# A change to a kernel

A Trainium2 kernel in raw Bass. Each change is traced through the code before it is run; then its result is given, and at the end why.

## The inputs

From the reference program:

~~~python
kernel_name = 'mk_audio_tower_d1_tok_audfeat768_r4_405c2b'
~~~

The reference program's inputs, by name, type and shape:

~~~text
x: float32 [4, 1024, 192]
L0_tok_w_dw: float32 [192, 1, 7]
L0_tok_b_dw: float32 [192]
L0_tok_w_pw: float32 [192, 192, 1]
L0_tok_b_pw: float32 [192]
L0_tok_gamma: float32 [192]
L0_tok_beta: float32 [192]
L0_attn_Wq: float32 [192, 192]
L0_attn_Wk: float32 [192, 192]
L0_attn_Wv: float32 [192, 192]
L0_attn_Wo: float32 [192, 192]
L0_ffn_Wg: float32 [192, 8]
L0_ffn_bg: float32 [8]
L0_ffn_W1: float32 [8, 192, 768]
L0_ffn_b1: float32 [8, 768]
L0_ffn_W2: float32 [8, 768, 192]
L0_ffn_b2: float32 [8, 192]
L0_ffn_Wv: float32 [192]
L0_ffn_bv: float32 []
L0_ffn_Wm: float32 [192]
L0_ffn_bm: float32 []
L0_ffn_Wo: float32 [2, 192]
L0_ffn_bo: float32 [192]
L0_ffn_bk_scale: float32 []
~~~

## The kernel

This version passes the check below. Parts that the changes do not touch are left out, as marked.

~~~python
from contextlib import ExitStack
import concourse.bass as bass
from concourse import mybir
P = 128
F32 = mybir.dt.float32
I32 = mybir.dt.int32
BF16 = mybir.dt.bfloat16
ALU = mybir.AluOpType
ACT = mybir.ActivationFunctionType
AX = mybir.AxisListType.X
B, S, D = 4, 1024, 192
DC = D // 2
DL = D - 128
TAPS = 7
HALO = TAPS // 2
N = S // 2
NT = N // P
TT = B * NT
NC = D // 2 + 1
# ... lines 20 to 22 left out
HEADS, HD = 12, 16
QUAD = 32
# ... lines 25 to 27 left out
PARTS = 3
Q_PART = ((0,), (1,), (2,), (0, 1))
K_PART = ((0, 1), (0, 1), (0, 1), (2,))
FOUR = len(Q_PART)
STACK_LOADS = 2 * FOUR
# ... lines 33 to 35 left out
GROUPS = [pair_units(0, g) for g in range(HG)]
for g in range(HG):
    GROUPS += [[(j, tuple(range(4 * g, 4 * g + 4)))] for j in (3, 2)] + [pair_units(1, g)]
UNITS = [unit for group in GROUPS for unit in group]
NU = len(UNITS)
LAST_OF_HEADS = [max(n for n, (j, heads) in enumerate(UNITS) if heads[0] // 4 == g) for g in range(HG)]
E, HID = 8, 768
# ... lines 43 to 50 left out
CH = N // LCH
GR = 4
SL = LCH // GR
# ... lines 54 to 62 left out
class Steps:
    def __init__(self, eng, sem):
        self.eng, self.sem, self.count = eng, sem, 0
# ... lines 66 to 69 left out
    def settle(self, but=0):
        self.eng.wait_ge(self.sem, self.count - but)
# ... lines 72 to 74 left out
def ahead(eng, sem, value):
    if not (isinstance(value, int) and value <= 0):
        eng.wait_ge(sem, value)
def build(nc, t):
    with ExitStack() as ctx:
        def sb(name, shape, dt=F32):
            return ctx.enter_context(nc.sbuf_tensor(name, shape, dt))
        def sem(name):
            return ctx.enter_context(nc.semaphore(name))
        ring = [ctx.enter_context(nc.psum_tensor(f"ring{i}", [P, 2, 512], F32)) for i in range(2)]
# ... lines 85 to 92 left out
        ring4 = [r[:, :, :].rearrange("p a (b n) -> p (a b) n", b=2) for r in ring]
        wdw = sb("wdw", [P, 2, TAPS])
        vec2 = sb("vec2", [P, 2, 2])
        wpw = sb("wpw", [P, 2, D])
# ... lines 97 to 99 left out
        wq = sb("wq", [P, 2, D])
        wk = sb("wk", [P, 2, D])
        wv = sb("wv", [P, 2, D])
        wo = sb("wo", [P, 2, D])
        ident = sb("ident", [P, P])
# ... lines 105 to 114 left out
        w1a = sb("w1a", [P, E * HID])
# ... lines 116 to 119 left out
        at = 2 * NF * N
        xin = w2[:, at:at + 2 * (S + 2 * HALO)].rearrange("p (c n) -> p c n", c=2)
        at += 2 * (S + 2 * HALO)
# ... lines 123 to 126 left out
        assert at <= E * HC * D
# ... lines 128 to 131 left out
        def rows_of(h):
            return slice(DL * h, DL * h + DL)
        w1b_area = sb("w1b", [P, E * HID])
        w1b = w1b_area[:, 0:E * HID // 2]
        stacks = w1b_area[:].bitcast(BF16).rearrange("p (s h n) -> p s h n", s=2, h=HEADS)
        q_stack, k_stack = stacks[:, 0, :, :], stacks[:, 1, :, :]
# ... lines 138 to 142 left out
        wide = sb("wide", [P, 2 * S])
        conv = wide[:, 0:S].rearrange("p (h n) -> p h n", h=2)
        conv_s = wide[:, S:S + N]
# ... lines 146 to 148 left out
        y = sb("y", [P, NT, D])
        xn = sb("xn", [P, NT, D])
        xnT_area = sb("xnT", [P, 2 * N])
        x2T_area = sb("x2T", [P, 2 * N])
# ... lines 153 to 162 stand in the diff
            return ap[DL * h:DL * h + DL, N:PACKED]
# ... lines 164 to 173 stand in the diff
        taps = probs[:, 0:TAPS * P].rearrange("p (k c) -> p k c", k=TAPS)
# ... lines 175 to 180 stand in the diff
        projected = att_all[:, 0:2, 0:2 * D].rearrange("p a (i d) -> p a i d", i=2)
        oT = sb("oT", [P, HG, N])
        rden = sb("rden", [P, 2, 2 * HEADS])
        h_all = sb("h_all", [P, TT, D])
# ... lines 185 to 189 left out
        nz = sb("nz", [P, NT])
# ... lines 191 to 208 left out
        xs = [probs[:, 2 * P * i:2 * P * i + 2 * P] for i in range(2)]
        at = 2 * 2 * P
        ys = [probs[:, at + (D + 1) * i:at + (D + 1) * (1 + i)] for i in range(2)]
        at += 2 * (D + 1)
        hT = [probs[:, at + HID * i:at + HID * (i + 1)].rearrange("p (c n) -> p c n", n=P)
              for i in range(2)]
        w1_wide = [area[:, 0:HID] for area in (q_area, k_area)]
        w1_pair = [area[:, HID:HID + HID // 2] for area in (q_area, k_area)]
        b1_col = [area[:, HID + HID // 2:HID + HID // 2 + HC] for area in (q_area, k_area)]
# ... lines 218 to 247 left out
        sums_of = [ring[0][:, 0, :], ring[0][:, 1, :], ring[1][:, 0, :], ring[1][:, 1, :],
                   att[0], att[1], att[2], misc]
        scan_tab = xn[:].rearrange("p t d -> p (t d)")[:, 0:LEVELS * P + LEVELS * 16 + B * CH + P]
# ... lines 251 to 256 left out
        part_dram = [dram(f"{n}_parts", (PARTS, HD, HEADS, N), BF16) for n in "qk"]
# ... lines 258 to 262 left out
        assert 2 * B * CH == E * TT
# ... lines 264 to 272 left out
        conv_done = sem("conv_done")
# ... lines 274 to 277 left out
        gh_zeroed, gh_copied = sem("gh_zeroed"), sem("gh_copied")
        row_done = sem("token_dft_done")
        a_copied = sem("cosine_part_copied")
        y_done = sem("y_done")
# ... lines 282 to 288 stand in the diff
        xt_copied = sem("xnT_copied")
        q_done, k_done, v_done = sem("q_done"), sem("k_done"), sem("v_done")
        v_copied = sem("v_copied")
        pre_done = sem("prefix_done")
        pre_copied = sem("prefix_copied")
        s_done = sem("scores_done")
        sq_done = sem("squared")
        p_ready = sem("weights_ready")
        av_done = sem("weights_used")
# ... lines 298 to 300 left out
        back_done, back_copied = sem("attention_turned_back"), sem("attention_turned_back_copied")
# ... lines 302 to 337 left out
        CONV = [(wdw, "w_dw"), (vec2, "vec2"), (ident, "ident")]
        FRONT = [(wpw, "w_pw"), (dft_c, "dft_c"), (cos_n, "cos_n"), (sin_n, "sin_n")]
        ATTN = [(gamma, "gamma"), (beta, "beta"), (wq, "wq"), (wk, "wk"), (wv, "wv"),
                (wo, "wo"), (pick, "pick"), (sel, "sel"), (pref, "pref"), (steps, "steps"), (ones, "ones")]
        MOE = [(tri_strict, "tri_strict"), (rev, "rev"), (thr, "thr"), (tidx, "tidx"), (wgm, "wgm"),
               (wvrow, "wvrow"), (bvcol, "bvcol"), (onecol, "onecol"), (scale3, "scale3"), (token_row, "token_row"),
               (b1t, "b1t")]
        TILE_PAIRS = (SLOT_TILES - 1) // 2
        LAST_PAIR = TILE_PAIRS - 1
# ... lines 347 to 352 stand in the diff
            front(0)
            project(0)
            front(1)
            attend(0)
            project(1)
            for b in range(1, B):
                if b + 1 < B:
                    front(b + 1)
# ... lines 361 to 366 stand in the diff
                    eng.wait_ge(out_ready, B * i + b + 1)
                    first = NT * b + 2 * i
                    eng.dma_start(t["out"][P * first:P * first + 2 * P, :].rearrange("(n p) d -> p n d", p=P),
                                  h_all[:, first:first + 2, :]).then_inc(s_out, 16)
        @block.sync
        def _(sp):
            def load(dst, name, s):
                sp.dma_start(dst if isinstance(dst, bass.AP) else dst[:], t[name]).then_inc(s, 16)
            def load_x(b):
                if b > 0:
                    sp.wait_ge(tap_sums_done, min(b, 2))
                    sp.wait_ge(conv_done, 2 * b)
                sp.dma_start(xin[:, 0, HALO:HALO + S], t["x"][b, 0:P, :]).then_inc(s_x, 16)
                for h in range(2):
                    first = HALO - 2 * h
                    sp.dma_start(xin[rows_of(h), 1, first:first + S], t["x"][b, P:D, :]).then_inc(s_x, 16)
            load_x(0)
            for dst, name in FRONT:
                load(dst, name, s_wf)
            for dst, name in ATTN:
                load(dst, name, s_wa)
# ... lines 388 to 422 stand in the diff
            for dst, name in MOE:
                load(dst, name, s_wm)
            sp.dma_start(w1a[:], t["w1a"]).then_inc(s_w1a, 16)
# ... lines 426 to 430 left out
            sp.wait_ge(conv_done, 2 * B)
            sp.wait_ge(s_stack, 16 * STACK_LOADS * B)
            sp.dma_start(w2[:], t["w2"]).then_inc(s_w2, 16)
            sp.wait_ge(s_done, NU * B)
            sp.dma_start(w1b, t["w1b"]).then_inc(s_w1b, 16)
            sp.wait_ge(wo_done, B)
            sp.dma_start(b2, t["b2"].to_broadcast([P, E * D])).then_inc(s_w2, 16)
            sp.wait_ge(xt_done, 2 * B)
# ... lines 439 to 442 left out
            def load_meta(part, first, last):
                sp.dma_start(meta[:, first:last, :], xs_dram[P * first:P * last, D:ROW].rearrange(
                    "(t p) k -> p t k", p=P)).then_inc(s_meta[part], 16)
            def load_pair(i):
                for value, slot in ((2 * i, 1), (2 * i + 1, 0)):
                    ahead(sp, xst_done, value)
# ... lines 449 to 458 left out
            sp.wait_ge(conv_done, 2 * B)
            sp.wait_ge(pw_done, 2 * B)
            sp.dma_start(wide[:], sc_dram[None, :].to_broadcast([P, B * N])).then_inc(s_sc_in, 16)
# ... lines 462 to 486 left out
        def _(pool):
# ... lines 488 to 491 left out
            nc.gpsimd.memset(xin[:, :, HALO + S:], 0.0).then_inc(zeroed, 1)
            nc.gpsimd.memset(va[:], 0.0).then_inc(pool_step, 1)
            pool.wait_ge(pool_step, 3)
            nc.gpsimd.memset(va[:, :, :, HD:HD + 1], 1.0).then_inc(zeroed, 1)
# ... lines 496 to 499 left out
            def attend(b):
                if b == B - 1:
                    pool.wait_ge(v_done, B)
                    nc.gpsimd.memset(xnT[DC:DC + 1, 1, :], 1.0).then_inc(ones_rows, 1)
                    pool.wait_ge(q3_ready, B)
                    pool.wait_ge(k3_ready, B)
                    pool.wait_ge(k2_ready, B)
                    nc.gpsimd.memset(x2T[DC:DC + 1, 1, :], 1.0).then_inc(ones_rows, 1)
                for n in range(NU):
                    pool.wait_ge(sq_done, NU * b + n + 1)
# ... lines 510 to 514 left out
            for n, tiles in enumerate(PASSES):
# ... lines 516 to 531 left out
        def _(act):
            def front(b):
                act.wait_ge(col_done, 2 * b + 1)
                if b > 0:
                    act.wait_ge(row_done, b)
                else:
                    act.wait_ge(gh_zeroed, 1)
# ... lines 539 to 544 stand in the diff
                    act.wait_ge(xt_done, 2 * b)
                nc.scalar.activation(y[:, 0:2, 0:NC], ring4[1][:, 0:2, NS:D], ACT.Copy).then_inc(a_copied, 1)
                nc.scalar.activation(xn[:, 0:2, 0:NS], ring4[1][:, 0:2, 0:NS], ACT.Copy).then_inc(a_copied, 1)
            def attend(b):
                if b == B - 1:
                    for done in range(B - 1):
                        turned(done)
                if b == 0:
                    act.wait_ge(s_wa, 16 * len(ATTN))
                for n in range(NU):
                    j, heads = UNITS[n]
                    act.wait_ge(s_done, NU * b + n + 1)
                    if n == 0 and b > 0:
                        act.wait_ge(wo_done, b)
                    if n >= 4 or b > 0:
                        act.wait_ge(av_done, NU * b + n - 3)
                    bank = (ring if len(heads) == 2 else ring4)[n % 2]
# ... lines 562 to 565 left out
            def sums(b):
                for g in range(HG):
                    act.wait_ge(av_done, NU * b + LAST_OF_HEADS[g] + 1)
                    if g == 0 and b > 0:
                        act.wait_ge(tok_done, 2 * b)
                    nc.scalar.activation(oT[:, g, :], att[g], ACT.Copy).then_inc(ot_copied, 1)
            def turned_back(b):
                act.wait_ge(back_done, 2 * b + 2)
                nc.scalar.activation(att_T, ring_packed[0], ACT.Copy).then_inc(back_copied, 1)
            def project(b):
                if b == 0:
                    copy_taps(1)
                if b > 0:
                    act.wait_ge(v_done, b)
                for c in range(2):
                    act.wait_ge(xt_done, 2 * b + c + 1)
                    columns = (slice(0, N), slice(N, PACKED))[c]
# ... lines 583 to 597 stand in the diff
                else:
                    act.wait_ge(av_done, NU * b)
                nc.scalar.activation(va[:, :, :, 0:HD],
                                     ring4[1][:, :, 0:D].rearrange("p t (h d) -> p t h d", d=HD),
# ... lines 602 to 607 stand in the diff
            for dst, name in CONV:
                act.dma_start(dst[:], t[name]).then_inc(s_wc, 16)
            act.wait_ge(s_wc, 16 * len(CONV))
            nc.scalar.activation(gh[:, 0, 0:TAPS], wdw[:, 0, :], ACT.Identity, bias=vec2[:, 0, 1:2]
# ... lines 612 to 619 left out
            def turned(b):
                act.wait_ge(t2_done, b + 1)
                if b == 0:
                    act.wait_ge(k3_ready, B)
                if b >= 2:
                    act.wait_ge(lg_done, b - 1)
                nc.scalar.activation((xnT, x2T)[b % 2][0:DC, :, :], turn_bank(b)[0:DC, :, :],
                                     ACT.Copy).then_inc(t2_copied, 1)
# ... lines 628 to 631 left out
            def copy_slots(i, slot):
                act.wait_ge(xst_done, i + 1)
                ahead(act, up_done, i - 1)
                nc.scalar.activation(xsT[slot][:], att[slot][:, 0:2 * P].rearrange("p (c n) -> p c n", c=2),
                                     ACT.Copy).then_inc(xst_copied, 1)
            def gelu(i, slot):
                act.wait_ge(w1_fetched, 3 * i + 3)
                act.wait_ge(up_done, i + 1)
                ahead(act, dn_done, i - 1)
                for c in range(HC):
                    nc.scalar.activation(hT[slot][:, c, :], ring[slot][:, c % 2, P * (c // 2):P * (c // 2) + P],
# ... lines 643 to 656 left out
            with act.Fori(1, TILE_PAIRS - 1) as i:
                pair(i)
            pair(LAST_PAIR, last=True)
            store_out(act, 1)
# ... lines 661 to 667 stand in the diff
                if b > 0:
                    dve.wait_ge(pw_done, 2 * b)
                long = lambda h: (xin[:, 0, :], conv[:, h, :], h, 0)
# ... lines 671 to 677 stand in the diff
                        w = wdw[:, c, tap:tap + 1]
                        if tap == 0:
                            ins = nc.vector.tensor_scalar(dst, src, w, vec2[:, 0, c:c + 1], ALU.mult, ALU.add)
                        else:
# ... lines 682 to 689 stand in the diff
                st.settle()
                for i in range(NT):
                    st.mark(nc.vector.bn_aggr(mv[:, i, :], stats[:, i, :]))
                st.settle()
# ... lines 694 to 696 left out
                for _ in range(RSQRT_ROUNDS):
                    st.then(nc.vector.tensor_tensor(nz[:], ny[:], ny[:], ALU.mult))
                    st.then(nc.vector.scalar_tensor_tensor(nz[:], nz[:], -0.5, nx[:], ALU.mult, ALU.mult))
                    st.then(nc.vector.scalar_tensor_tensor(ny[:], nz[:], 1.5, ny[:], ALU.add, ALU.mult))
                for i in range(NT):
                    st.mark(nc.vector.tensor_scalar(dst(i), src(i), mv[:, i, 0:1], ny[:, i:i + 1],
                                                    ALU.subtract, ALU.mult))
                st.settle()
            def pool(b):
                V = nc.vector
                even_n = N // 2
                def gather(into, bank, c):
                    st.then(V.tensor_reduce(into, bank, AX, ALU.max))
                    st.then(V.tensor_scalar(into, into, vec2[:, 1, c:c + 1], 0.0, ALU.add, ALU.max))
                def fold(of, low, high, h):
                    near, far = of[:, 0:P], of[:, even_n - h:even_n - h - P:-1]
                    V.tensor_tensor(low, near, far, ALU.add).then_inc(pool_done, 1)
                    V.tensor_tensor(high[:, 1 - h:], near[:, 1 - h:], far[:, 1 - h:], ALU.subtract).then_inc(pool_done, 1)
# ... lines 715 to 717 left out
                gather(pooled[:, :, 0:even_n], ring[0][:, :, :].rearrange("p h (n two) -> p h n two", two=2), 0)
# ... lines 719 to 721 left out
                gather(pooled_s[:, 0:even_n], in_pairs(ring[1][:, 0, :]), 1)
                for h in range(2):
                    fold(pooled_s[rows_of(h), :], even_s[rows_of(h), :], odd_s[rows_of(h), :], h)
            def untangle(b):
                dve.wait_ge(row_done, b + 1)
                if b > 0:
                    dve.wait_ge(xt_done, 2 * b)
                st.mark(nc.vector.tensor_copy(y[:, 2:4, 0:NC], ring4[1][:, 2:4, NS:D]))
                nc.vector.tensor_copy(xn[:, 2:4, 0:NS], ring4[1][:, 2:4, 0:NS]).then_inc(y_done, 1)
                st.settle()
                dve.wait_ge(y_done, b + 1)
                dve.wait_ge(a_copied, 2 * (b + 1))
                sine = xn[:, :, 0:NS]
                st.then(nc.vector.tensor_tensor(y[:, :, D - 1:NC - 1:-1], y[:, :, 1:NC - 1], sine, ALU.add))
                st.then(nc.vector.tensor_tensor(y[:, :, 1:NC - 1], y[:, :, 1:NC - 1], sine, ALU.subtract))
            def normalise(b):
# ... lines 738 to 740 left out
                else:
                    dve.wait_ge(xt_done, 2 * b)
                hb = h_all[:, NT * b:NT * b + NT, :]
                g3 = gamma[:, None, :].to_broadcast([P, NT, D])
                b3 = beta[:, None, :].to_broadcast([P, NT, D])
                st.then(nc.vector.tensor_tensor(hb, y[:], g3, ALU.mult))
                st.then(nc.vector.tensor_tensor(hb, hb, b3, ALU.add))
                layernorm(lambda i: h_all[:, NT * b + i, :], lambda i: xn[:, i, :])
                nc.vector.tensor_copy(nz[:, 0:1], xn[:, 0, 0:1]).then_inc(xn_ready, 1)
            def front(b):
                pool(b)
                if b == 0:
                    convolve(1, (0,))
# ... lines 754 to 756 left out
                untangle(b)
                normalise(b)
                if b == 0:
                    convolve(1, (1,))
# ... lines 761 to 780 stand in the diff
            def attend(b):
                if b == B - 1:
                    choose(0)
                    place(0)
            def normalise_again(b):
                layernorm(lambda i: h_all[:, NT * b + i, :], lambda i: x2_all[:, NT * b + i, 0:D])
                nc.vector.tensor_copy(nz[:, 0:1], x2_all[:, NT * b, 0:1]).then_inc(x2_ready, 1)
            def divide(b):
                for a in range(2):
                    dve.wait_ge(tok_done, 2 * b + a + 1)
                    st.then(nc.vector.reciprocal(rden[:, a, :], by_token[:, a, :, HD]))
                    nc.vector.tensor_tensor(attended[:, a, :, :], by_token[:, a, :, 0:HD],
                                            rden[:, a, :, None].to_broadcast([P, 2 * HEADS, HD]), ALU.mult
                                            ).then_inc(o_ready, 1)
            def add_attended(b):
# ... lines 796 to 798 left out
                nc.vector.tensor_copy(nz[:, 0:1], h_all[:, NT * b, 0:1]).then_inc(attn_added, 1)
# ... lines 800 to 803 left out
            def choose(n):
# ... lines 805 to 811 left out
                over = lambda ap: ap[:, tiles, None].to_broadcast(shape)
                revb = rev[:, None, :].to_broadcast(shape)
                st.then(V.tensor_reduce(mx[:, tiles], le, AX, ALU.max))
                V.tensor_tensor(ex[:, tiles, :], le, over(mx), ALU.subtract).then_inc(nd_ready, 1)
# ... lines 816 to 819 left out
            def place(n):
# ... lines 821 to 824 left out
                wide_e = lambda ap: ap[:, :, None].to_broadcast([P, E, nt])
                wide_t = lambda ap: ap[:, None, :].to_broadcast([P, nt, E])
# ... lines 827 to 832 left out
                first = tile_of(excl)[:, :, 0]
# ... lines 834 to 907 left out
            st.settle()
            nc.vector.tensor_tensor(taps, ident[:, None, :].to_broadcast([P, TAPS, P]),
                                    wdw[:, 1, :, None].to_broadcast([P, TAPS, P]), ALU.mult
# ... lines 911 to 913 left out
            convolve(0)
            order(front, project, attend)
            def fetch_w1(i, slot):
                e = dve.value_load(te_i[0:1, bass.ds(i, 1)], min_val=0, max_val=E - 1)
                ahead(dve, up_done, i - 1)
                V.tensor_copy(w1_wide[slot], w1a[:, bass.ds(e * HID, HID)]).then_inc(w1_fetched, 1)
                V.tensor_copy(w1_pair[slot], w1b[:, bass.ds(e * (HID // 2), HID // 2)]).then_inc(w1_fetched, 1)
                ahead(dve, gelu_done, HC * (i - 1))
                V.tensor_copy(b1_col[slot], b1t[:, bass.ds(e * HC, HC)]).then_inc(w1_fetched, 1)
            def count_higher(i):
                b = i // NT
                if i > 1:
                    st.settle(but=1)
                st.mark(V.tensor_scalar((junk, junk2)[i % 2], wide[:, N * b:N * b + N], score[:, i:i + 1], None,
                                        ALU.is_gt, ALU.add, accum_out=pos[:, i:i + 1]))
            def copy_out(i, slot, pair):
                e = dve.value_load(te_i[0:1, bass.ds(i, 1)], min_val=0, max_val=E - 1)
                ahead(dve, s_ys[slot], 16 * pair)
# ... lines 932 to 946 left out
            def spread(i):
                part = i - IN_DRAM
                at_lane, at_step = meta[:, i, 2:3], meta[:, i, 3:4]
                if part == 0:
                    dve.wait_ge(s_ids, 16)
                one = own_lane[part]
                st.mark(V.tensor_scalar(own_value[part], lane_ids[:, 0:LCH], at_step, None, ALU.is_equal))
                st.then(V.tensor_scalar(one, lane_ids[:, ::-1], at_lane, None, ALU.is_equal))
# ... lines 955 to 962 stand in the diff
            fetch_w1(1, 1)
            add_attended(B - 1)
            normalise_again(B - 1)
# ... lines 966 to 971 left out
            for i in range(SLOT_TILES - 1):
# ... lines 973 to 990 left out
                if i == SURE + TT - 1:
                    st.settle()
# ... lines 993 to 997 left out
            half = B * CH
            lanes = att[1][:, 256:256 + LCH]
            st.mark(V.tensor_scalar(v2[0:half, :], lanes[0:half, :], bvcol[0:half, 0:1], -V_MAX, ALU.add, ALU.max))
            st.then(V.tensor_scalar(v2[half:P, :], lanes[half:P, ::-1], bvcol[half:P, 0:1], -V_MAX,
# ... lines 1002 to 1005 left out
            for l in range(SL):
                new, one, two = qq[:, l + 2, :, :, :], qq[:, l + 1, :, :, :], qq[:, l, :, :, :]
                st.mark(V.tensor_tensor(new, one, two, ALU.add))
                st.then(V.tensor_tensor(qv[:], one[:, :, ::-1, :],
                                        vv[:, :, l, :, None].to_broadcast([P, GR, 2, 2]), ALU.mult))
# ... lines 1011 to 1013 left out
            for k in range(2):
                src = qq[:, SL + 1 - k, :, :, :]
# ... lines 1016 to 1061 left out
            st.settle()
# ... lines 1063 to 1069 left out
            st.mark(V.tensor_tensor(fb[:, 0, :, :], fb[:, 0, :, :], fb[:, 1, :, :], ALU.subtract))
# ... lines 1071 to 1076 left out
            flipped = misc[0:half, P:P + 2 * LCH].rearrange("p (k l g) -> p k l g", k=2, g=GR)
            cc = fb[0:half, 0:2, :, :]
            st.then(V.tensor_tensor(cc, fa[0:half, :, :, :], flipped[:, :, ::-1, ::-1], ALU.add))
            by_step = lambda ap: ap.rearrange("p g l -> p l g")
            st.mark(V.tensor_tensor(cc[:, 0, :, :], cc[:, 0, :, :], by_step(vv[0:half, :, :, 1]), ALU.subtract))
            st.then(V.tensor_scalar(cc[:, 1, :, :], cc[:, 1, :, :], 1.0, None, ALU.add))
            sq = fb[0:half, 2:4, :, :]
            den, rec = fb[0:half, 4, :, :], fb[0:half, 5, :, :]
# ... lines 1085 to 1093 left out
            V.tensor_tensor(by_q, gg[:, :, None, :].to_broadcast([half, 2, 4, LCH]),
                            mask_q[:, None, :, :].to_broadcast([half, 2, 4, LCH]), ALU.mult
# ... lines 1096 to 1105 left out
        def _(pe):
            def keep_clock(n, bank=att[2]):
                for _ in range(n):
                    nc.tensor.matmul(bank[:, 0:2 * P], idle[:, 0:P], idle[:], start=True, stop=True)
# ... lines 1110 to 1124 stand in the diff
                for h in range(2):
# ... lines 1126 to 1133 stand in the diff
                last.then_inc(pw_done, 1)
            def transform(b):
                middle = ring[1][:, 1, 0:NC]
                parts = ((even, even_s, slice(0, NC)), (odd, odd_s, slice(NC, D)))
                pe.wait_ge(pool_done, 8 * b + 4)
                for i in range(NF):
                    for src, _, dst in parts:
                        nc.tensor.matmul(ring[0][:, i, dst], src[:, i, :], dft_c[:, 0, dst], start=(dst.start == 0), stop=False)
                nc.tensor.matmul(middle, pooled[:, 0, P:2 * P], dft_c[:, 0, 0:NC], start=True, stop=False)
                pe.wait_ge(pool_done, 8 * b + 8)
                nc.tensor.matmul(middle, pooled_s[rows_of(0), P:2 * P], dft_c[rows_of(0), 1, 0:NC], start=False, stop=True
                                 ).then_inc(col_done, 1)
                for _, src, dst in parts:
                    for i in range(NF):
# ... lines 1148 to 1153 stand in the diff
                    for i in range(NF):
                        nc.tensor.matmul(cosine, cos_n[:, i, P * k:P * k + P], gh[:, i, 0:NC],
                                         start=(i == 0), stop=False)
                    nc.tensor.matmul(cosine, sin_n[:, 0, P * k:P * k + P], gh[:, 0, D:D + NC],
# ... lines 1158 to 1162 left out
            def turn_channels(src, wait, done):
                for i in range(NT):
                    wait(i)
                    h, k = divmod(i, 2)
                    last = nc.tensor.transpose(long_tokens(ring_packed[0], h)[:, P * k:P * k + P], src[:, i, 0:P], ident[:])
                last.then_inc(done, 1)
                for k in range(2):
                    for h in range(2):
                        last = nc.tensor.matmul(short_tokens(ring_packed[0], h)[:, P * k:P * k + P],
                                                src[:, 2 * h + k, P:D], ident[:], start=True, stop=True)
                last.then_inc(done, 1)
            def by_tokens(out, src, w):
                for i in range(NT):
                    h, k = divmod(i, 2)
                    nc.tensor.matmul(out[i], long_tokens(src, h)[:, P * k:P * k + P], w[:, 0, :], start=(k == 0), stop=False)
                for k in range(2):
                    for h in range(2):
                        last = nc.tensor.matmul(out[2 * h + k], short_tokens(src, h)[:, P * k:P * k + P],
                                                w[DL * h:DL * h + DL, 1, :], start=False, stop=(k == 1))
                return last
            def project(b):
                pe.wait_ge(xn_ready, b + 1)
                if b > 0:
                    pe.wait_ge(sq_done, NU * b)
# ... lines 1187 to 1225 stand in the diff
                for i in range(NT):
                    at = HG * HC4 * (i % 2)
                    nc.tensor.matmul(att[i // 2][:, at:at + HG * HC4], sel[:, i, :], pref[:], start=True, stop=False)
                    for g in range(HG):
# ... lines 1230 to 1234 left out
            def turn_back(b):
                turn_channels(att_tok, lambda i: pe.wait_ge(o_ready, 2 * b + i // 2 + 1), back_done)
            def output(b):
                pe.wait_ge(back_copied, b + 1)
                by_tokens([projected[:, i // 2, i % 2, :] for i in range(NT)], att_T, wo).then_inc(wo_done, 1)
            def attend(b):
                pe.wait_ge(s_stack, 16 * STACK_LOADS * (b + 1))
                def scores(n):
                    j, heads = UNITS[n]
                    bank = (ring if len(heads) == 2 else ring4)[n % 2]
# ... lines 1245 to 1247 left out
                    if n >= 2:
                        pe.wait_ge(sq_done, NU * b + n - 1)
                    for at, h in enumerate(heads):
                        last = nc.tensor.matmul(bank[:, at, 0:N - P * j],
                                                k_stack[:, h, P * j:P * j + P], q_stack[:, h, P * j:N],
                                                start=True, stop=True)
                    last.then_inc(s_done, 1)
                def values(n):
# ... lines 1256 to 1258 left out
                    pe.wait_ge(p_ready, NU * b + n + 1)
                    for at, h in enumerate(heads):
# ... lines 1261 to 1264 left out
                    last.then_inc(av_done, 1)
                first = [sum(len(group) for group in GROUPS[:i]) for i in range(len(GROUPS) + 1)]
                for n in range(NU + 2):
                    if n < NU:
# ... lines 1269 to 1271 left out
                    for i in range(len(GROUPS)):
                        if first[i + 1] - 1 == n - 2:
# ... lines 1274 to 1326 left out
            for b in range(1, B):
# ... lines 1328 to 1331 left out
                if b + 1 == B:
# ... lines 1333 to 1336 left out
                    for done in range(b):
                        if done == b - 1:
                            turn(done)
                        pe.wait_ge(t2_copied, done + 1)
# ... lines 1341 to 1344 left out
            pe.wait_ge(sq_done, NU * B)
# ... lines 1346 to 1353 left out
            def turn_slots(i, slot, loads):
# ... lines 1355 to 1357 left out
                nc.tensor.transpose(att[slot][:, P:2 * P], xs[slot][:, P:2 * P], ident[:]).then_inc(xst_done, 1)
            def up(i, slot):
# ... lines 1360 to 1366 left out
                for c in range(HC):
                    rows = slice((D - P) * (c % 2), (D - P) * (c % 2 + 1))
# ... lines 1369 to 1405 left out
            nc.tensor.transpose(misc[0:TT, 2 * P:3 * P], score[:], ident[:]).then_inc(st_done, 1)
# ... lines 1407 to 1418 left out
            nc.tensor.transpose(misc[0:TT, 384:384 + P], mask[:], ident[:]).then_inc(mt_done, 1)
# ... lines 1420 to 1449 left out
            for i in range(2):
                for b in range(B):
                    rows = slice(QUAD * b, QUAD * b + QUAD)
# ... lines 1453 to 1500 left out
    row = P * np.arange(TT)[None, :] + p[:, None]
# ... lines 1502 to 1530 left out
    row = QUAD * (m // CH) + 2 * (m % CH // 4)
# ... lines 1532 to 1548 left out
~~~

## The check

Each version is built for the chip and then run in the instruction-level simulator with its race detector on. The run must end, and the outputs must be finite and agree with the reference within bounds. A version can fail by a data race, a semaphore race, a deadlock, NaN or inf, wrong values, a read of memory that it has not written, or a refusal by the build. The simulator fills memory that was never written with NaN and refuses most reads of bytes that still belong to an earlier tile.

## Change 1, to the kernel above

~~~diff
--- before.py
+++ after.py
@@ -153,10 +153,6 @@
         xnT, x2T = (area[0:DC + 1, :].rearrange("p (c n) -> p c n", c=2) for area in (xnT_area, x2T_area))
         HALF = N // 2
         PACKED = N + HALF
-        def long_part(ap, h):
-            return ap[:, 2 * HALF * h:2 * HALF * h + HALF]
-        def short_part(ap, h):
-            return ap[DL * h:DL * h + DL, HALF:2 * HALF]
         def long_tokens(ap, h):
             return ap[:, HALF * h:HALF * h + HALF]
         def short_tokens(ap, h):
@@ -164,10 +160,11 @@
         xn_packed = xnT_area[:, 0:PACKED]
         q_area = sb("q_area", [P, 2 * HID])
         k_area = sb("k_area", [P, 2 * HID])
-        assert PARTS * PACKED // 2 <= 2 * HID
-        q_parts, k_parts = ([area[:, i * PACKED // 2:(i + 1) * PACKED // 2].bitcast(BF16)
-                             for i in range(PARTS)] for area in (q_area, k_area))
-        rest = x2T_area[:, 0:PACKED]
+        def parts_in(area, first):
+            return [area[:, first + i * HALF:first + (i + 1) * HALF].bitcast(BF16) for i in range(PARTS)]
+        assert 2 * PARTS * HALF <= 2 * HID
+        q_parts, k_parts, s_parts = parts_in(q_area, 0), parts_in(k_area, 0), parts_in(q_area, PARTS * HALF)
+        q_sum, k_sum, s_sum = ring[1][:, 0, :], ring[0][:, 0, :], ring[0][:, 1, :]
         ring_packed = [r[:, :, :].rearrange("p a n -> p (a n)")[:, 0:PACKED] for r in ring]
         va = sb("va", [P, NT, HEADS, QUAD])
         probs = sb("probs", [P, 4 * 2 * N])
@@ -175,6 +172,7 @@
         prob = probs[:].rearrange("p (a h n) -> p a h n", a=4, h=2)
         prob4 = probs[:].rearrange("p (a h n) -> p a h n", a=4, h=4)
         by_token = att_all[:, 0:2, 0:2 * HG * HC4].rearrange("p a (h d) -> p a h d", d=HR)
+        q_left, k_left, s_left = x2T_area[:, 0:N], x2T_area[:, N:2 * N], probs[:, 2 * S:2 * S + N]
         attended = probs[:, 0:NT * D].rearrange("p (a h d) -> p a h d", a=2, d=HD)
         att_tok = probs[:, 0:NT * D].rearrange("p (t d) -> p t d", d=D)
         att_T = probs[:, S:S + PACKED]
@@ -282,7 +280,8 @@
         xn_ready = sem("xn_ready")
         q1_ready, q2_ready, q3_ready = sem("q_part1"), sem("q_part2"), sem("q_part3")
         k1_ready, k2_ready, k3_ready = sem("k_part1"), sem("k_part2"), sem("k_part3")
-        q_rest, k_rest = sem("q_rest"), sem("k_rest")
+        q_rest, k_rest, s_rest = sem("q_rest"), sem("k_rest"), sem("short_rest")
+        s1_ready, s2_ready, s3_ready = sem("short_part1"), sem("short_part2"), sem("short_part3")
         s_part_out = [sem("q_parts_stored"), sem("k_parts_stored")]
         s_stack = sem("stacks_loaded")
         xt_done = sem("xn_transposed")
@@ -347,6 +346,7 @@
         assert SLOT_TILES % 2 == 1
         IN_DRAM = SLOT_TILES - 2
         assert SURE == 5 and SURE % 2 == 1
+        TAPS_EARLY = 5
         WARM_START, WARM_CONV, WARM_FOLD = 26, 26, 20
         WARM_PROJECT, WARM_EXPERTS, WARM_FEATURES, WARM_ROWS = 56, 32, 14, 10
         def order(front, project, attend):
@@ -361,6 +361,12 @@
                 attend(b)
                 if b + 1 < B:
                     project(b + 1)
+        def load_rows(eng, dst, dram_, parts):
+            if len(parts) == 1:
+                src = dram_[parts[0]].rearrange("d h n -> d (h n)")[:, None, :].to_broadcast([HD, 2, HEADS * N])
+            else:
+                src = dram_[0:2].rearrange("i d h n -> d i (h n)")
+            eng.dma_start(dst.rearrange("p h n -> p (h n)"), src).then_inc(s_stack, 16)
         def store_out(eng, odd):
             for i in range(2):
                 for b in range(odd, B, 2):
@@ -388,35 +394,25 @@
             load_x(1)
             def front(b):
                 if 0 < b < B - 1:
+                    sp.wait_ge(s_stack, 16 * STACK_LOADS * b)
                     load_x(b + 1)
             def project(b):
-                def store_parts(dram_, parts, ready, out):
-                    for i in range(PARTS):
-                        sp.wait_ge(ready[i], b + 1)
-                        if b > 0 and i == 0:
-                            sp.wait_ge(s_stack, 16 * STACK_LOADS * b)
-                        rows = dram_[i].rearrange("d h n -> (d h) n")
-                        sp.dma_start(rows[0:P, :].rearrange("p (a n) -> p a n", a=2),
-                                     parts[i].rearrange("p (a n) -> p a n", n=HALF)[:, 0::2, :]).then_inc(out, 16)
-                        for h in range(2):
-                            sp.dma_start(rows[P:D, HALF * h:HALF * h + HALF], short_part(parts[i], h)).then_inc(out, 16)
-                store_parts(part_dram[0], q_parts, (q1_ready, q2_ready, q3_ready), s_part_out[0])
-                store_parts(part_dram[1], k_parts, (k1_ready, k2_ready, k3_ready), s_part_out[1])
-                sp.wait_ge(s_part_out[0], 16 * 3 * PARTS * (b + 1))
+                if b > 0:
+                    sp.wait_ge(s_stack, 16 * STACK_LOADS * b)
+                for i in range(PARTS):
+                    rows = [d[i].rearrange("d h n -> (d h) n") for d in part_dram]
+                    sp.wait_ge((q1_ready, q2_ready, q3_ready)[i], b + 1)
+                    sp.dma_start(rows[0][0:P, :], q_parts[i]).then_inc(s_part_out[0], 16)
+                    sp.wait_ge((k1_ready, k2_ready, k3_ready)[i], b + 1)
+                    sp.dma_start(rows[1][0:P, :], k_parts[i]).then_inc(s_part_out[1], 16)
+                    sp.wait_ge((s1_ready, s2_ready, s3_ready)[i], b + 1)
+                    for h in range(2):
+                        sp.dma_start(rows[h][P:D, :], s_parts[i][rows_of(h), :]).then_inc(s_part_out[h], 16)
+                sp.wait_ge(s_part_out[0], 16 * 2 * PARTS * (b + 1))
                 if b > 0:
                     sp.wait_ge(s_done, NU * b)
-                def load_rows(dst, dram_, parts):
-                    if len(parts) == 1:
-                        src = dram_[parts[0]].rearrange("d h n -> d (h n)")[:, None, :].to_broadcast(
-                            [HD, 2, HEADS * N])
-                    else:
-                        src = dram_[0:2].rearrange("i d h n -> d i (h n)")
-                    sp.dma_start(dst.rearrange("p h n -> p (h n)"), src).then_inc(s_stack, 16)
                 for j, parts in enumerate(Q_PART):
-                    load_rows(q_stack[j::FOUR, :, :], part_dram[0], parts)
-                sp.wait_ge(s_part_out[1], 16 * 3 * PARTS * (b + 1))
-                for j, parts in enumerate(K_PART):
-                    load_rows(k_stack[j::FOUR, :, :], part_dram[1], parts)
+                    load_rows(sp, q_stack[j::FOUR, :, :], part_dram[0], parts)
             def attend(b):
                 pass
             sp.dma_start(xs_dram, t["empty_rows"]).then_inc(s_fill, 16)
@@ -539,6 +535,8 @@
                 nc.scalar.activation(gh[0:1, 0, D:D + NC], ring[1][0:1, 1, 0:NC], ACT.Copy).then_inc(gh_copied, 1)
                 act.wait_ge(col_done, 2 * b + 2)
                 nc.scalar.activation(gh[:, :, 0:D], ring[0][:, :, 0:D], ACT.Copy).then_inc(gh_copied, 1)
+                if b > 0:
+                    prefixes(b - 1)
                 act.wait_ge(row_done, b + 1)
                 if b > 0:
                     act.wait_ge(xn_ready, b)
@@ -583,15 +581,17 @@
                     nc.scalar.activation(xn_packed[:, columns], ring_packed[0][:, columns], ACT.Copy).then_inc(xt_copied, 1)
                 if b > 0:
                     sums(b - 1)
-                for s, part, ready1, ready2, rest_ready, r, out in (
-                        (q_done, q_parts, q1_ready, q2_ready, q_rest, 1, s_part_out[0]),
-                        (k_done, k_parts, k1_ready, k2_ready, k_rest, 0, s_part_out[1])):
-                    act.wait_ge(s, b + 1)
+                for source, total, into, ready, freed in (
+                        (q_done, q_sum, q_parts, q1_ready, s_part_out[0]), (q_done, k_sum, k_parts, k1_ready, s_part_out[1]),
+                        (k_done, s_sum, s_parts, s1_ready, s_part_out[1])):
+                    act.wait_ge(source, b + 1)
                     if b > 0:
-                        act.wait_ge(out, 16 * 3 * PARTS * b)
-                    nc.scalar.activation(part[0], ring_packed[r], ACT.Copy).then_inc(ready1, 1)
-                    act.wait_ge(rest_ready, b + 1)
-                    nc.scalar.activation(part[1], rest, ACT.Copy).then_inc(ready2, 1)
+                        act.wait_ge(freed, 16 * 2 * PARTS * b)
+                    nc.scalar.activation(into[0], total, ACT.Copy).then_inc(ready, 1)
+                for left, into, left_ready, ready in ((q_left, q_parts, q_rest, q2_ready), (k_left, k_parts, k_rest, k2_ready),
+                                                      (s_left, s_parts, s_rest, s2_ready)):
+                    act.wait_ge(left_ready, b + 1)
+                    nc.scalar.activation(into[1], left, ACT.Copy).then_inc(ready, 1)
                 act.wait_ge(v_done, b + 1)
                 if b == 0:
                     act.wait_ge(zeroed, 2)
@@ -602,6 +602,13 @@
                                      ACT.Copy).then_inc(v_copied, 1)
                 if b > 0:
                     turned_back(b - 1)
+                    act.wait_ge(s_done, NU * b)
+                act.wait_ge(s_part_out[1], 16 * 2 * PARTS * (b + 1))
+                for j, parts in enumerate(K_PART):
+                    load_rows(act, k_stack[j::FOUR, :, :], part_dram[1], parts)
+                if b == B - 1:
+                    prefixes(b)
+            def prefixes(b):
                 act.wait_ge(pre_done, b + 1)
                 nc.scalar.activation(pref[0:NT, :], misc[0:NT, 2 * P:2 * P + HG * HC4], ACT.Copy
                                      ).then_inc(pre_copied, 1)
@@ -661,7 +668,7 @@
         @block.vector
         def _(dve):
             st = Steps(dve, dve_step)
-            def convolve(b, halves=(0, 1)):
+            def convolve(b, halves=(0, 1), some=range(TAPS)):
                 dve.wait_ge(s_x, 48 * (b + 1))
                 if b == 0:
                     dve.wait_ge(s_wc, 16 * len(CONV))
@@ -671,7 +678,7 @@
                 chains = [long(h) for h in halves]
                 if b >= 2 and 0 in halves:
                     chains.append((xin[:, 1, :], conv_s, 0, 1))
-                for tap in range(TAPS):
+                for tap in some:
                     for src, dst, h, c in chains:
                         dst = in_pairs(dst)
                         src = of_parity(src[:, tap:tap + S], h)
@@ -682,8 +689,9 @@
                             st.settle(but=len(chains) - 1)
                             ins = nc.vector.scalar_tensor_tensor(dst, src, w, dst, ALU.mult, ALU.add)
                         st.mark(ins)
-                st.settle()
-                nc.vector.tensor_scalar(nz[:, 0:1], nz[:, 0:1], 1.0, None, ALU.mult).then_inc(conv_done, len(halves))
+                if TAPS - 1 in some:
+                    st.settle()
+                    nc.vector.tensor_scalar(nz[:, 0:1], nz[:, 0:1], 1.0, None, ALU.mult).then_inc(conv_done, len(halves))
             def layernorm(src, dst):
                 for i in range(NT):
                     st.mark(nc.vector.bn_stats(stats[:, i, :], src(i)))
@@ -761,20 +769,26 @@
                 elif b < B - 1:
                     convolve(b + 1, (0,))
             def project(b):
-                for src, part, ready1, rest_ready, ready2, ready3 in (
-                        (ring_packed[1], q_parts, q1_ready, q_rest, q2_ready, q3_ready),
-                        (ring_packed[0], k_parts, k1_ready, k_rest, k2_ready, k3_ready)):
-                    dve.wait_ge(ready1, b + 1)
-                    nc.vector.tensor_tensor(rest, src, part[0], ALU.subtract
-                                            ).then_inc(rest_ready, 1)
-                    dve.wait_ge(ready2, b + 1)
-                    dve.wait_ge(rest_ready, b + 1)
-                    nc.vector.tensor_tensor(part[2], rest, part[1], ALU.subtract).then_inc(ready3, 1)
-                    dve.wait_ge(ready3, b + 1)
+                if 0 < b < B - 1:
+                    convolve(b + 1, (1,), range(TAPS_EARLY))
+                for total, into, left, ready, left_ready in ((q_sum, q_parts, q_left, q1_ready, q_rest),
+                                                             (k_sum, k_parts, k_left, k1_ready, k_rest),
+                                                             (s_sum, s_parts, s_left, s1_ready, s_rest)):
+                    if left_ready is s_rest and b > 0:
+                        dve.wait_ge(av_done, NU * b)
+                    dve.wait_ge(ready, b + 1)
+                    nc.vector.tensor_tensor(left, total, into[0], ALU.subtract).then_inc(left_ready, 1)
+                for into, left, ready, left_ready, last_ready in ((q_parts, q_left, q2_ready, q_rest, q3_ready),
+                                                                  (k_parts, k_left, k2_ready, k_rest, k3_ready),
+                                                                  (s_parts, s_left, s2_ready, s_rest, s3_ready)):
+                    dve.wait_ge(left_ready, b + 1)
+                    dve.wait_ge(ready, b + 1)
+                    nc.vector.tensor_tensor(into[2], left, into[1], ALU.subtract).then_inc(last_ready, 1)
+                dve.wait_ge(s3_ready, b + 1)
                 if b > 0:
                     divide(b - 1)
                     if b < B - 1:
-                        convolve(b + 1, (1,))
+                        convolve(b + 1, (1,), range(TAPS_EARLY, TAPS))
                 if b == B - 1:
                     add_attended(b - 1)
                     normalise_again(b - 1)
@@ -955,8 +969,8 @@
                 st.then(V.scalar_tensor_tensor(one, lane_ids, at_lane, one, ALU.is_equal, ALU.add))
             dve.wait_ge(te_ready, 1)
             dve.wait_ge(s_w1a, 16)
-            dve.wait_ge(s_part_out[0], 16 * 3 * PARTS * B)
-            dve.wait_ge(s_part_out[1], 16 * 3 * PARTS * B)
+            dve.wait_ge(s_part_out[0], 16 * 2 * PARTS * B)
+            dve.wait_ge(s_part_out[1], 16 * 2 * PARTS * B)
             divide(B - 1)
             dve.wait_ge(s_w1b, 16)
             fetch_w1(0, 0)
@@ -1110,15 +1124,16 @@
             def pointwise(b):
                 if b > 0:
                     pe.wait_ge(gh_copied, 2 * b)
-                    ahead(pe, back_copied, b - 1)
                     pe.wait_ge(y_done, b)
                     pe.wait_ge(a_copied, 2 * b)
-                if b == 1:
-                    pe.wait_ge(k_rest, 1)
-                    pe.wait_ge(v_copied, 1)
-                pe.wait_ge(conv_done, 2 * b + 1)
+                    pe.wait_ge(v_copied, b)
                 for h in range(2):
                     pe.wait_ge(conv_done, 2 * b + 1 + h)
+                    nc.tensor.matmul(ring[1][rows_of(h), 0, :], wpw[:, 0, P:D], conv[:, h, :], start=True, stop=False)
+                if b > 0:
+                    pe.wait_ge(s_rest, b)
+                    ahead(pe, back_copied, b - 1)
+                for h in range(2):
                     nc.tensor.matmul(ring[0][:, h, :], wpw[:, 0, 0:P], conv[:, h, :], start=True, stop=False)
                 if b < 2:
                     pe.wait_ge(tap_sums_copied, b + 1)
@@ -1126,8 +1141,6 @@
                     last = nc.tensor.matmul(ring[0][:, h, :], wpw[rows_of(h), 1, 0:P], conv_s[rows_of(h), :],
                                             start=False, stop=True)
                 last.then_inc(pw_done, 1)
-                for h in range(2):
-                    nc.tensor.matmul(ring[1][rows_of(h), 0, :], wpw[:, 0, P:D], conv[:, h, :], start=True, stop=False)
                 for h in range(2):
                     last = nc.tensor.matmul(ring[1][rows_of(h), 0, :], wpw[rows_of(h), 1, P:D], conv_s[rows_of(h), :],
                                             start=False, stop=True)
@@ -1148,6 +1161,8 @@
                         last = nc.tensor.matmul(ring[0][:, i, dst], src[rows_of(i), :], dft_c[rows_of(i), 1, dst],
                                                 start=False, stop=(dst.start > 0))
                 last.then_inc(col_done, 1)
+                if b > 0:
+                    prefixes(b - 1)
                 pe.wait_ge(gh_copied, 2 * b + 2)
                 for k in range(NT):
                     cosine, sine = ring4[1][:, k, NS:D], ring4[1][:, k, 0:NS]
@@ -1187,39 +1202,43 @@
                 turn_channels(xn, lambda i: None, xt_done)
                 if b == 0:
                     keep_clock(10, misc)
-                for r, w, done in ((1, wq, q_done), (0, wk, k_done)):
-                    out = ring_packed[r]
-                    if r == 1:
-                        pe.wait_ge(xt_copied, 2 * b + 1)
-                    for h in range(2):
-                        nc.tensor.matmul(long_part(out, h), w[:, 0, 0:P], long_tokens(xn_packed, h), start=True, stop=False)
-                    for h in range(2):
-                        nc.tensor.matmul(short_part(out, h), w[:, 0, P:D], long_tokens(xn_packed, h), start=False, stop=False)
-                    if r == 1:
-                        pe.wait_ge(xt_copied, 2 * b + 2)
-                    for h in range(2):
-                        nc.tensor.matmul(long_part(out, h), w[DL * h:DL * h + DL, 1, 0:P], short_tokens(xn_packed, h),
-                                         start=False, stop=(h == 1))
-                    for h in range(2):
-                        last = nc.tensor.matmul(short_part(out, h), w[DL * h:DL * h + DL, 1, P:D],
-                                                short_tokens(xn_packed, h), start=False, stop=True)
-                    last.then_inc(done, 1)
+                pe.wait_ge(xt_copied, 2 * b + 1)
+                nc.tensor.matmul(q_sum, wq[:, 0, 0:P], xn_packed[:, 0:N], start=True, stop=False)
+                pe.wait_ge(xt_copied, 2 * b + 2)
+                nc.tensor.matmul(k_sum, wk[:, 0, 0:P], xn_packed[:, 0:N], start=True, stop=False)
+                for h, w in enumerate((wq, wk)):
+                    nc.tensor.matmul(s_sum[rows_of(h), :], w[:, 0, P:D], xn_packed[:, 0:N], start=True, stop=False)
+                half = lambda ap, h: ap[:, HALF * h:HALF * h + HALF]
+                for turn_ in range(2):
+                    for i, (total, w) in enumerate(((q_sum, wq), (k_sum, wk))):
+                        h = (i + turn_) % 2
+                        last = nc.tensor.matmul(half(total, h), w[rows_of(h), 1, 0:P], short_tokens(xn_packed, h),
+                                                start=False, stop=(turn_ == 1))
+                last.then_inc(q_done, 1)
+                for turn_ in range(2):
+                    for i, w in enumerate((wq, wk)):
+                        h = (i + turn_) % 2
+                        last = nc.tensor.matmul(half(s_sum[rows_of(i), :], h), w[rows_of(h), 1, P:D],
+                                                short_tokens(xn_packed, h), start=False, stop=(turn_ == 1))
+                last.then_inc(k_done, 1)
                 if b > 0:
                     turn_attended(b - 1)
                 pe.wait_ge(q_rest, b + 1)
                 by_tokens([ring4[1][:, i, 0:D] for i in range(NT)], xn_packed, wv).then_inc(v_done, 1)
                 if b > 0:
-                    pe.wait_ge(k_rest, b + 1)
+                    pe.wait_ge(s_rest, b + 1)
                     turn_back(b - 1)
                 else:
                     keep_clock(8, misc)
+                if b == B - 1:
+                    prefixes(b)
+                    output(b - 1)
+            def prefixes(b):
                 pe.wait_ge(v_copied, b + 1)
                 for j in range(NT):
                     last = nc.tensor.matmul(misc[0:NT, 2 * P:2 * P + HG * HC4], steps[:, j, :],
                                             va[:, j, :, 0:HR], start=(j == 0), stop=(j == NT - 1))
                 last.then_inc(pre_done, 1)
-                if b == B - 1:
-                    output(b - 1)
             def turn_attended(b):
                 pe.wait_ge(pre_copied, b + 1)
                 pe.wait_ge(ot_copied, HG * (b + 1))
~~~

### Trace

1. Hunks in order.
- `long_part`/`short_part` go. `parts_in` puts q_parts at q_area 0:768, k_parts at k_area 0:768 and s_parts at q_area 768:1536. `q_sum` is ring[1] bank 0, `k_sum` ring[0] bank 0, `s_sum` ring[0] bank 1.
- q_left and k_left are x2T_area halves; s_left is probs 2048:2560. Four new semaphores; `TAPS_EARLY`; `load_rows` is shared.
- SP: load_x gains an s_stack wait, stores are recounted to `2 * PARTS`, and K stack loads move to ACT.
- ACT: `prefixes` moves into front(b+1) (the last batch keeps it in project), with new part loops.
- DVE: convolve split by taps, new remainder loops, final waits rescaled.
- PE: pointwise reordered, prefixes moved, q/k/short projections rewritten.

2. Shapes. HALF=256 fp32 columns, bitcast to 512 bf16, is one full part of N=512 tokens. The assert gives 2·3·256=1536 ≤ 1536. probs has 4096 columns, so s_left ends inside it at 2560. Each new name is defined after `probs`, `ring` and the areas it slices. The four extra semaphores are few against the 256 on the core, of which some are reserved, though the total in use is not printed.

3. Projection arithmetic. Does each output get every channel once? Channels 0:128 come from `xn_packed[:, 0:N]` with start=True over a whole bank. The short channels of token half h sit on rows 64h:64h+64, columns 512:768. Turn 0 does q half 0 and k half 1; turn 1 does q half 1 and k half 0. Both halves accumulate once, with w rows matching h. s_sum puts q's 64 channels on rows 0:64 and k's on 64:128. Their start matmuls write different quadrants, and the Trainium skill's PSUM page says a start clears bits per bank and quadrant, so neither clears the other. The alternation also puts adjacent different row tiles into different banks or quadrants.

4. Overwrites by these matmuls. `q_sum` needs ring[1] bank 0 free. Its front readers precede xn_ready b+1, and scores are covered by `pe.wait_ge(sq_done, NU * b)`. `k_sum` and `s_sum` overwrite the transposes in ring[0], both behind `xt_copied, 2 * b + 2`, when both ACT copies are done.

5. q_done is incremented on the last k_sum matmul, and ACT uses it for q_sum and k_sum. MATMULs complete in program order by the TensorE page, so both are ready. PE meanwhile writes s_sum, which is another bank. DVE reads a sum only after that part's `ready`, so ACT has left that bank; ACT then reads the next one. No same-bank pair remains.

6. Reuse. Values write ring[1] after q_rest b+1, the last read of q_sum. turn_back writes ring[0] after s_rest b+1. DVE is strict FIFO and k_left precedes s_left, so k_sum is released too; the DVE waits on k1_ready and s1_ready carry ACT's reads.

7. pointwise(b). For b=1, ring[1] bank 0 is written after `v_copied, 1`, y_done and a_copied, covering the value copy that reads that bank. ring[0] follows `s_rest, b` and `ahead(pe, back_copied, b - 1)`: zero for b=1, and 1 and 2 for b=2 and 3, which are turned_back(0) and turned_back(1). The removed k_rest wait is subsumed by s_rest. conv half h still has its own conv_done wait.

8. Part buffers and counts. s_part_out[0] gets three q stores and three short stores: 96 per batch; s_part_out[1] likewise. s_parts has rows in both stores, yet its ACT entry waits only on s_part_out[1]. Can row half 0 be overwritten too early? The q entry earlier in the same loop waits s_part_out[0] ≥ 96b, which closes it. Batch b's k store can already be adding when that second s_part_out[1] wait runs, but ACT had passed 96b before giving k1_ready, so no different increments meet it. part 2 is written by DVE behind q1/k1/s1_ready, hence behind those waits.

9. Remainders. q_left and k_left are read by ACT (q2, k2) and by DVE (q3, k3) after the rest semaphores. At the end the pool row in x2T waits q3, k3 and k2 for B; turned(0) on ACT waits k3_ready B before turned(1) writes x2T. s_left overlaps prob slot 2. `dve.wait_ge(av_done, NU * b)` covers old readers. Batch b's new weights need scores, which need s_stack, which needs the s3 stores. Whether a left-out alias also uses these columns is not shown.

10. Stacks. ACT's K loads wait s_part_out[1] ≥ 96(b+1), all k rows and short rows 64:128, and s_done NU·b. Q loads stay on SP behind s_part_out[0]. PE waits for all eight loads, 128(b+1). Batch b+1 K loads cannot start early: they need stores that SP issues after `s_stack` ≥ 128(b+1), so counts do not mix. That wait also guards the DRAM parts against overwriting.

11. Prefixes. The order is project(0), front(1), attend(0), project(1), front(2), attend(1), project(2), front(3), attend(2), project(3), attend(3). PE runs prefixes(0) in front(1), after col_done 4; ACT copies after gh_copied 4. PE's following `gh_copied, 2 * b + 2` was incremented before ACT waits pre_done, so no cycle forms. project(1) needs pre_copied 1, already issued. At b=3, prefixes(2) falls in front(3) and prefixes(3) in project(3): four increments. va is rewritten only after later v_done; pref after pre_done, behind PE's earlier reads. Some other use of misc is in left-out lines; printed warm-up matmuls on misc precede prefixes(0).

12. Possible cycles in project(b). ACT gives q1, k1, s1; DVE gives the rests; ACT gives second parts; DVE gives thirds and then divides. PE turn_attended needs only sums and pre_copied, both earlier. ACT's turned_back waits on DVE divide, which needs tok_done from PE before values. K loads wait on SP stores already fed by s3. SP's wait in front(b) for 128b needs ACT project(b-1), which precedes. All run forward.

13. Convolve split. For b=1, half 1 of batch 2 runs taps 0-4, one chain; tap 5 starts with `st.settle(but=0)`, ordering it after tap 4 despite the intervening divide. Only the call with tap 6 increments conv_done, by 1. PE front(2) waits 5 and 6, both reached. Writes to conv follow pw_done 4, x behind s_x.

14. Tail. DVE waits 96·4 on both store semaphores before fetch_w1 overwrites q_area and k_area, so short stores have finished reading.

15. Weighing: no printed line yields a fault. The riskiest new access is s_left inside probs, closed by `dve.wait_ge(av_done, NU * b)` and the s_stack chain; next is pointwise's early ring[1] write, closed by `pe.wait_ge(v_copied, b)`. The residue is unseen aliases and misc users. The forecast is a pass.

Verdict before the run: it passes the check (chance of passing: 84 in 100).

### Result

The version failed with a data race.

~~~text
PsumBankConflict: PSUM bank conflict (core 0): PE WRITE(ring1) and the earlier PE WRITE(ring1) both use PSUM bank 2, partitions 0-31, and nothing orders them: the earlier instruction is PE instruction #203 and engine PE is only synchronized with PE instructions through #188. PSUM collision: two Tensor Engine matmuls from different row tiles (stationary operands at SBUF partitions 0 and 64, tiling mode 64x128) write the same PSUM bank quadrant (partitions 0-127 and 0-127) without ordering. The PE array runs different row tiles of one tiling mode concurrently; on trn2 this is NRT error 1004 (PSUM_COLLISION) at 4 or more fp32 columns per matmul and silently wrong sums at 1-2 columns.
Prior Instruction I-3945 :  PE Matmult out=[dt.float32@ring1_set:[[1024, 128], [1, 256]]] in=[dt.float32@xnT_set+512:[[1024, 64], [1, 256]], dt.float32@wq_set+192:[[384, 64], [1, 128]]] start_tensor_calc=False stop_tensor_calc=False tile_size=(64, 128) tile_position=(0, 0) 
Current Instruction I-3947 :  PE Matmult out=[dt.float32@ring1_set+256:[[1024, 128], [1, 256]]] in=[dt.float32@xnT_set+66048:[[1024, 64], [1, 256]], dt.float32@wq_set+24768:[[384, 64], [1, 128]]] start_tensor_calc=False stop_tensor_calc=True tile_size=(64, 128) tile_position=(64, 0) 
~~~

## Trying a fix

The message names two TensorE writes to ring1 bank 2, which is `q_sum`. Prior I-3945 has row tile (0, 0), from turn 0: q, h = 0, columns 0:256. Current I-3947 has row tile (64, 0), from turn 1: q, h = 1, columns 256:512. Only one k matmul stands between them, and no wait separates the turns. Disjoint columns do not help within one bank and quadrant. The new `turn_` loops over `q_sum` caused this; the old `long_part` put its halves in different banks. Trace step 3 checked only adjacent matmuls, missing this pair. The `s_sum` loop repeats the slip on each 64-partition half. One repair is completion of turn 0 before turn 1. Grouping all turn-0 writes before one semaphore wait covers `q_sum`, `k_sum` and `s_sum` while keeping the full-width parts and their stores.

~~~diff
--- before.py
+++ after.py
@@ -288,4 +288,5 @@
         xt_copied = sem("xnT_copied")
         q_done, k_done, v_done = sem("q_done"), sem("k_done"), sem("v_done")
+        first_turn_done = sem("first_row_turn_done")
         v_copied = sem("v_copied")
         pre_done = sem("prefix_done")
@@ -1211,10 +1212,13 @@
                 half = lambda ap, h: ap[:, HALF * h:HALF * h + HALF]
                 for turn_ in range(2):
+                    if turn_ == 1:
+                        last.then_inc(first_turn_done, 1)
+                        pe.wait_ge(first_turn_done, b + 1)
                     for i, (total, w) in enumerate(((q_sum, wq), (k_sum, wk))):
                         h = (i + turn_) % 2
                         last = nc.tensor.matmul(half(total, h), w[rows_of(h), 1, 0:P], short_tokens(xn_packed, h),
                                                 start=False, stop=(turn_ == 1))
-                last.then_inc(q_done, 1)
-                for turn_ in range(2):
+                    if turn_ == 1:
+                        last.then_inc(q_done, 1)
                     for i, w in enumerate((wq, wk)):
                         h = (i + turn_) % 2
~~~

Turn 0 ends with a short k matmul that increments `first_turn_done` once per batch; PE waits for b + 1 before changing the row tile of any sum. Within a turn, same-mode writes from different row tiles use different banks or quadrants. `q_done` still follows both long sums, and `k_done` the short sum, so consumers keep their counts. The wait depends only on earlier PE work. The main risk is a later fault in left-out uses of `misc`, `ring` or `probs`. Chance of passing: 80 in 100.

The patched version passed the check.

The run confirms that one PE wait on `first_turn_done` between the turns removes the reported conflict and that no other fault shows; the patched version was not run on a chip. The patch cures the fault and mends `k_sum` and `s_sum` alike. It gives up overlap between the two turns, and `q_done` now also follows the first turn's short pair. The full-width parts and their stores stay.

## Why change 1 failed

The deciding rule stands in the message and on the Trainium skill's PSUM page: different row tiles of one tiling mode must not write one bank and quadrant unordered. Before the change, `long_part` gave each row tile its own bank and the two `short_part` halves used partitions 0-63 and 64-127. The first long half and the second short half did share a bank and quadrants from different row tiles, but their stationary operands have 128 and 64 columns, so they are not of one tiling mode. No wait was needed under this rule.

A chip is exposed too: the page reports error 1004 at 4 or more columns, and these matmuls have 256. Whether this spacing overlaps on silicon was not run.

The trace in hindsight. Step 3 went wrong: "The alternation also puts adjacent different row tiles into different banks or quadrants." That is true of neighbours and was taken as enough. The matmul two places later was not compared, and being adjacent is not the rule. Listing the row tile of every matmul per bank, for all three sums, shows both row tiles in each.

Step 5 relied on program-order completion for `q_done`. That holds for the readers, but it does not keep two row tiles' writes apart in a bank. Its "No same-bank pair remains" compared readers with writers and left out PE's own row tiles. Step 15's "no printed line yields a fault" is false, and the riskiest access named there was misplaced.

To carry over. When 64-row contractions are moved so that both halves of an output share a PSUM bank, list the row tile, bank and quadrant of every matmul up to the next wait that shows them complete, not just of neighbours; two row tiles of one tiling mode in one bank and quadrant need an ordering, even on disjoint columns.
